# Splitting the score-maxima preparation between ScalarE and VectorE, and moving the routing running sums from VectorE to GpSimd

A Trainium2 kernel in raw Bass, reviewed for correctness before it was run.

## The reference

~~~python
import numpy as np
import jax
import jax.numpy as jnp
def _softmax(x, axis=-1):
    return jax.nn.softmax(x, axis=axis)
def _gelu(x):
    return jax.nn.gelu(x, approximate=True)
def _silu(x):
    return jax.nn.silu(x)
def _sigmoid(x):
    return jax.nn.sigmoid(x)
def _layernorm(x, axis=-1, eps=1e-05):
    m = jnp.mean(x, axis=axis, keepdims=True)
    v = jnp.var(x, axis=axis, keepdims=True)
    return (x - m) / jnp.sqrt(v + eps)
def _scatter_add(tgt, idx, src, axis=0):
    return tgt.at[idx].add(src)
def _segment_sum(src, seg, n):
    return jax.ops.segment_sum(src, seg, n)
kernel_name = 'mk_flamingo_gated_d1_seqx_r8_0f966a'
def setup_inputs(seed: int=0):
    np.random.seed(seed)
    _w = jnp.asarray
    def _rec_inputs():
        import jax
        import jax.numpy as jnp
        _rk = jax.random.key(seed)
        x = -0.0002928 + 1 * jax.random.normal(jax.random.fold_in(_rk, 1), (8, 256, 128), jnp.float32)
        _lenS = 256 - jax.random.randint(jax.random.fold_in(_rk, 7), (8,), 0, max(1, 256 // 4) + 1, jnp.int32)
        _lenS2 = 64 - jax.random.randint(jax.random.fold_in(_rk, 8), (8,), 0, max(1, 64 // 4) + 1, jnp.int32)
        _ctx_1024P = jax.random.normal(jax.random.fold_in(_rk, 11), (8, 16, 128), jnp.float32)
        _ctx_1024c = jax.random.dirichlet(jax.random.fold_in(_rk, 511), 0.3 * jnp.ones((16,), jnp.float32), (8, 64))
        _ctx_1024t = jnp.einsum('bsk,bkd->bsd', _ctx_1024c, _ctx_1024P)
        _ctx_1024t = _ctx_1024t * jax.lax.rsqrt(jnp.mean(jnp.square(_ctx_1024t)) + 1e-12) * 0.953939
        ctx_1024 = 0.000227908 + 0.99994 * (_ctx_1024t + 0.3 * jax.random.normal(jax.random.fold_in(_rk, 611), (8, 64, 128), jnp.float32))
        _g = jax.random.normal(jax.random.fold_in(_rk, 9001), (2, 1), jnp.float32)
        _g = jnp.sign(_g) * jnp.maximum(jnp.abs(_g), 1.0) + (_g == 0) * 1.0
        g_xattn = _g[0]
        g_ffn = _g[1]
        return (x, ctx_1024, g_xattn, g_ffn)
    x, ctx_1024, g_xattn, g_ffn = _rec_inputs()
    def _L0_xattn_setup():
        import jax, jax.numpy as jnp
        import numpy as np
        HEADS = 16
        key = jax.random.key(seed)
        ks = jax.random.split(key, 6)
        b, n, m, dim = (2, 256, 64, 128)
        s = dim ** (-0.5)
        return {'x': jax.random.normal(ks[0], (b, n, dim), jnp.float32), 'mem': jax.random.normal(ks[1], (b, m, dim), jnp.float32), 'Wq': jax.random.normal(ks[2], (dim, dim), jnp.float32) * s, 'Wkv': jax.random.normal(ks[3], (dim, 2 * dim), jnp.float32) * s, 'Wout': jax.random.normal(ks[4], (dim, dim), jnp.float32) * s, 'bout': jnp.zeros((dim,), jnp.float32)}
    _L0_xattn_all = _L0_xattn_setup()
    _L0_xattn_in = {k: v for k, v in _L0_xattn_all.items() if k in ('Wq', 'Wkv', 'Wout', 'bout')}
    del _L0_xattn_all
    def _L0_ffn_setup():
        import jax, jax.numpy as jnp
        import numpy as np
        D = 128
        H = 512
        E = 8
        TOPK = 2
        CAP_F = 1.25
        key = jax.random.key(seed)
        ks = jax.random.split(key, 6)
        sc = 0.02
        return {'x': jax.random.normal(ks[0], (4, 256, D), jnp.float32), 'Wg': jax.random.normal(ks[1], (D, E), jnp.float32) * sc, 'bg': jnp.zeros((E,), jnp.float32), 'W1': jax.random.normal(ks[2], (E, D, H), jnp.float32) * sc, 'W2': jax.random.normal(ks[3], (E, D, H), jnp.float32) * sc, 'W3': jax.random.normal(ks[4], (E, H, D), jnp.float32) * sc}
    _L0_ffn_all = _L0_ffn_setup()
    _L0_ffn_in = {k: v for k, v in _L0_ffn_all.items() if k in ('Wg', 'bg', 'W1', 'W2', 'W3')}
    del _L0_ffn_all
    return {'x': x, 'ctx_1024': ctx_1024, 'g_xattn': g_xattn, 'g_ffn': g_ffn, 'L0_xattn_Wq': _L0_xattn_in['Wq'], 'L0_xattn_Wkv': _L0_xattn_in['Wkv'], 'L0_xattn_Wout': _L0_xattn_in['Wout'], 'L0_xattn_bout': _L0_xattn_in['bout'], 'L0_ffn_Wg': _L0_ffn_in['Wg'], 'L0_ffn_bg': _L0_ffn_in['bg'], 'L0_ffn_W1': _L0_ffn_in['W1'], 'L0_ffn_W2': _L0_ffn_in['W2'], 'L0_ffn_W3': _L0_ffn_in['W3']}
def reference(x, ctx_1024, g_xattn, g_ffn, L0_xattn_Wq, L0_xattn_Wkv, L0_xattn_Wout, L0_xattn_bout, L0_ffn_Wg, L0_ffn_bg, L0_ffn_W1, L0_ffn_W2, L0_ffn_W3):
    import jax
    import jax.numpy as jnp
    def _L0_xattn_ref(x, mem, Wq, Wkv, Wout, bout):
        import jax, jax.numpy as jnp
        import numpy as np
        HEADS = 16
        b, n, dim = x.shape
        h = HEADS
        d = dim // h
        scale = d ** (-0.5)
        mem_len = mem.shape[1]
        q = x @ Wq
        xc = jnp.concatenate((mem, x), axis=1)
        kv = xc @ Wkv
        k, v = jnp.split(kv, 2, axis=-1)
        def to_heads(t):
            bb, nn, _ = t.shape
            return t.reshape(bb, nn, h, d).transpose(0, 2, 1, 3)
        q, k, v = (to_heads(q), to_heads(k), to_heads(v))
        dots = jnp.einsum('bhid,bhjd->bhij', q, k) * scale
        j = dots.shape[-1]
        i_idx = jnp.arange(n)[:, None]
        j_idx = jnp.arange(j)[None, :]
        mask = j_idx > i_idx + mem_len
        dots = jnp.where(mask[None, None], -jnp.inf, dots)
        attn = jax.nn.softmax(dots, axis=-1)
        out = jnp.einsum('bhij,bhjd->bhid', attn, v)
        out = out.transpose(0, 2, 1, 3).reshape(b, n, dim)
        return out @ Wout + bout
    def _L0_ffn_ref(x, Wg, bg, W1, W2, W3):
        import jax, jax.numpy as jnp
        import numpy as np
        D = 128
        H = 512
        E = 8
        TOPK = 2
        CAP_F = 1.25
        b, s, d = x.shape
        xt = x.reshape(-1, d)
        T = xt.shape[0]
        capacity = int(T / E * CAP_F)
        gate_logits = xt @ Wg + bg
        top_v, top_i = jax.lax.top_k(gate_logits, TOPK)
        expert_label = jax.nn.one_hot(top_i, E, dtype=xt.dtype).sum(axis=1)
        seq = jnp.cumsum(expert_label, axis=0) * expert_label
        valid = (seq > 0) & (seq <= capacity)
        slot = (seq - 1.0).astype(jnp.int32)
        flat_idx = jnp.where(valid, jnp.arange(E, dtype=jnp.int32)[None, :] * capacity + slot, E * capacity)
        src = jnp.broadcast_to(xt[:, None, :], (T, E, d)).reshape(-1, d)
        buf = jnp.zeros((E * capacity + 1, d), xt.dtype).at[flat_idx.reshape(-1)].set(src)
        disp = buf[:-1].reshape(E, capacity, d)
        h = jax.nn.silu(jnp.einsum('ecd,edh->ech', disp, W1)) * jnp.einsum('ecd,edh->ech', disp, W2)
        out = jnp.einsum('ech,ehd->ecd', h, W3)
        out_flat = jnp.concatenate([out.reshape(E * capacity, d), jnp.zeros((1, d), xt.dtype)], axis=0)
        all_expert_output = out_flat[flat_idx]
        sel = jnp.take_along_axis(all_expert_output, top_i[:, :, None], axis=1)
        routing_w = jax.nn.softmax(top_v, axis=-1)
        y = (routing_w[:, :, None] * sel).sum(axis=1)
        return y.reshape(b, s, d)
    x = x + jnp.tanh(g_xattn[0]) * _L0_xattn_ref(_layernorm(x, axis=-1), ctx_1024, L0_xattn_Wq, L0_xattn_Wkv, L0_xattn_Wout, L0_xattn_bout)
    x = x + jnp.tanh(g_ffn[0]) * _L0_ffn_ref(_layernorm(x, axis=-1), L0_ffn_Wg, L0_ffn_bg, L0_ffn_W1, L0_ffn_W2, L0_ffn_W3)
    return x
_drawn_inputs = setup_inputs
def setup_inputs(seed=0):
    import zlib
    import numpy as np
    out = dict(_drawn_inputs(seed))
    spreads = {'L0_xattn_bout': (0.0, 0.1), 'L0_ffn_bg': (0.0, 0.8)}
    factors = {'L0_ffn_Wg': 8.0, 'L0_ffn_W1': 8.0, 'L0_ffn_W2': 8.0, 'L0_ffn_W3': 8.0}
    for name, (base, spread) in spreads.items():
        noise = np.random.default_rng([zlib.crc32(name.encode()), seed]).standard_normal(out[name].shape)
        drawn = base * np.exp(spread * noise) if base else spread * noise
        out[name] = jnp.asarray(drawn.astype(out[name].dtype))
    for name, factor in factors.items():
        out[name] = (out[name] * factor).astype(out[name].dtype)
    return out
~~~

## The kernel before

This version passed the check below.

Parts that the change does not touch are left out, as marked.

~~~python
import concourse.bass as bass
from concourse import mybir
from contextlib import ExitStack
def flamingo_gated_block(nc, x, ctx, g_xattn, g_ffn, wq, wk, wv, wout, bout, wg, bg, w1, w2, w3,
                         slots_dram, answers_dram, out):
    fp32, bf16 = mybir.dt.float32, mybir.dt.bfloat16
    i32, u32 = mybir.dt.int32, mybir.dt.uint32
    ALU = mybir.AluOpType
    ACT = mybir.ActivationFunctionType
    AX = mybir.AxisListType
    B, N, D = x.shape
    M = ctx.shape[1]
    HEADS, HD = 16, 8
    PAIRS = HEADS // 2
    UP = 4
    UNITS = 2 * B
    KEYS = M + N
    T = B * N
    TILES = T // 128
    GROUPS = ((0, 1), (1, 1), (2, 2), (4, 2), (6, 2))
    GROUP_OF = [g for g, (_, n) in enumerate(GROUPS) for _ in range(n)]
    STORES = B // 2
    E, _, H = w1.shape
    HC = H // 128
    TOPK = 2
    CAP = int(T / E * 1.25)
    SLOTS = E * CAP
    ST_TILES = (CAP + 127) // 128
    LAST = CAP - 128 * (ST_TILES - 1)
    SCALE = float(HD) ** -0.5
    RPD = 8
    ROWS = (0, 1, 2, 4, 5, 6)
    FIXED = 3
    QPART = (0, 0, 0, 1, 1, 2)
    KPART = (0, 1, 2, 0, 1, 0)
    VB = 18
    VBLKS = 3 * PAIRS * 2
    VW = 32
    C_ID, C_IDX, C_W, C_MEAN, C_RSTD = D, D + 1, D + 3, D + 5, D + 7
    ROW = D + 8
    NEVER = 1 << 22
    MASKED = -1e30
    CLEAR = 5
    EPS = 1e-5
    es = ExitStack()
    with es:
        def sb(name, shape, dt=fp32):
            return es.enter_context(nc.sbuf_tensor(name, shape, dt))
        def sem(name):
            return es.enter_context(nc.semaphore(name))
        PS = es.enter_context(nc.psum_tensor("PS", [128, 8, 512], fp32))
# ... lines 52 to 187 left out
        q2_done = sem("q2_done")
        k2_done = sem("k2_done")
        q3_done = sem("q3_done")
        k3_done = sem("k3_done")
        v_done = sem("v_done")
        stack_in = [sem(f"stack_in{g}") for g in range(len(GROUPS))]
        s_ready = sem("s_ready")
        max_done = sem("max_done")
        split_done = sem("split_done")
        mT_ready = sem("mT_ready")
        mrow_done = sem("mrow_done")
        m_in = [sem(f"m_in{i}") for i in range(2)]
        st_ready = sem("st_ready")
        exp_done = sem("exp_done")
        sel_done = sem("sel_done")
        pv_done = sem("pv_done")
        ot_done = sem("ot_done")
        oT_ready = sem("oT_ready")
        rec_done = sem("rec_done")
# ... lines 207 to 234 left out
        xT_ready = sem("xT_ready")
        xT_done = sem("xT_done")
        h_ready = sem("h_ready")
        gate_done = sem("gate_done")
        hid_done = sem("hid_done")
        yo_ready = sem("yo_ready")
        yr_done = sem("yr_done")
        added = sem("added")
        stored = sem("stored")
        S_ROUTE = 7
        S_WTS = 5
        S_STAT = 2 * TILES
        N_CONSTS = 17
        EVERY, BATCHES = range(UNITS), range(B)
        SL = 16
        AT_S1 = (-32, -28, -24, -21)
        AT_MAX = (-28, -27, -23, -18)
        AT_SPLIT = -16
        AT_MT = -13
        AT_MROW = -11
        AT_S2 = (0, 4, 8, 11)
        AT_EXP = (2, 7, 10, 15)
        AT_SEL = (1, 14)
        AT_PV = (21, 22, 25, 27, 29)
        AT_OTS = 31
        AT_OT = 34
        AT_INV = 34
        AT_NORM = 35
        AT_ATTT = 39
        AT_ATTC = 41
        AT_PROJ = 41
        AT_X1 = 44
        AT_STAT = (49, 49)
        AT_RSTD = 49
        AT_H2T = 58
        AT_H2C = 59
        AT_LG = 60
        AT_TOP = (63, 63, 65, 65, 67, 72, 73, 79)
        AT_E01 = 70
        AT_POS = 78
        AT_DEST = (70, 79, 80, 81, 82)
        AT_SENT = (93, 95, 101, 103)
        LATE = B - 2
        LATE_TOP = tuple(3 * SL + 12 + i // 2 for i in range(8))
        LATE_E01 = 3 * SL + 14
        LATE_POS = 3 * SL + 15
        LATE_DEST = (3 * SL + 15, 4 * SL, 4 * SL + 1, 4 * SL + 1, 4 * SL + 2)
        SENT_OF = {B - 3: (83, 84, 85, 86), B - 2: (84, 85, 86, 87), B - 1: (72, 73, 74, 75)}
        APART = (B - 2, B - 1)
        FILLED = {(t, s): 2 for t in (UNITS - 2, UNITS - 1) for s in (0, 4, 8, 12)}
        FILLED.update({(UNITS, 0): 2, (UNITS, 4): 2, (UNITS + 1, 4): 2, (UNITS + 1, 8): 1, (UNITS + 1, 10): 2,
                       (UNITS + 2, 11): 2})
        def due(tick, slot, at):
            n = SL * tick + slot - at
            return n // SL if n % SL == 0 else None
        def batch_due(tick, slot, at, late_at=None):
            U = due(tick, slot, at)
            if U in EVERY and U % 2 and (late_at is None or U // 2 < LATE):
                return U // 2
            if late_at is not None:
                U = due(tick, slot, late_at)
# ... lines 296 to 298 left out
        O = PS[:, 6, 0:N]
        MT = PS[:, 6, N:2 * N]
        OT = PS[:, 7, 0:N].rearrange("p (t j c) -> p t j c", t=2, j=UP)
        MISC = PS[:, 7, N:2 * N]
        LOGITS = PS[:, 7, 0:2 * E].rearrange("p (t e) -> p t e", e=E)
        POS = PS[:, 7, 2 * E:4 * E].rearrange("p (t e) -> p t e", e=E)
        POS_LATE = PS[:, 3, 0:2 * E].rearrange("p (t e) -> p t e", e=E)
        PT_COLS = ((64, 320, 0), (320, 512, 64), (0, 64, 192))
# ... lines 307 to 343 left out
        def stacked(eng, g):
            eng.wait_ge(stack_in[g], 16 * (14 if g else 12))
        @block.sync
        def _(sp):
# ... lines 348 to 440 left out
        def _(pool):
            nc.gpsimd.memset(ident[:, :], 0.0).then_inc(consts, 1)
            pool.wait_ge(consts, 1)
            nc.gpsimd.affine_select(out=ident[:, :], in_=ident[:, :], compare_op=ALU.not_equal, fill=1.0, base=0,
                                    pattern=[[-1, 128]], channel_multiplier=1).then_inc(consts, 1)
# ... lines 446 to 448 left out
            def rstd_of(g):
                b0, n = GROUPS[g]
                t0, t1 = 2 * b0, 2 * (b0 + n)
                pool.wait_ge(stat, 2 * t1)
                nc.gpsimd.tensor_scalar(veps[:, t0:t1], mv[:, t0:t1, 1], 1.0, EPS, ALU.mult, ALU.add
                                        ).then_inc(eps_added, 1)
                pool.wait_ge(eps_added, g + 1)
                nc.gpsimd.tensor_tensor(rstd[:, t0:t1], veps[:, t0:t1], half[:, 0:t1 - t0], ALU.pow
                                        ).then_inc(rstd_ready, 1)
            def third_parts(b):
                pool.wait_ge(q2_done, b + 1)
                nc.gpsimd.tensor_tensor(qp[:, 2, b, :], rq[b % 3], qp[:, 1, b, :], ALU.subtract).then_inc(q3_done, 1)
                pool.wait_ge(k2_done, b + 1)
                nc.gpsimd.tensor_tensor(kp[:, 2, b, :], rk[b % 3], kp[:, 1, b, :], ALU.subtract).then_inc(k3_done, 1)
            rstd_of(0)
            nc.gpsimd.memset(maskb[:, :], 0.0).then_inc(consts, 1)
# ... lines 465 to 467 left out
            rstd_of(1)
            pool.wait_ge(vp_zeroed, 2)
            for par in range(2):
                nc.gpsimd.memset(vones(0, 128, 0, 0, par, 2), 1.0).then_inc(vp_set, 1)
            pool.wait_ge(vp_set, 2)
            for par in range(2):
                nc.gpsimd.memset(vones(64, 128, 0, 2, par, 1), 1.0).then_inc(vp_set, 1)
            pool.wait_ge(vp_set, 4)
            rstd_of(2)
            pool.wait_ge(consts, 7)
            for i, p0 in enumerate((0, 64)):
                if i:
                    pool.wait_ge(consts, 9)
                mv_, hv = maskb[p0:p0 + 64, :], halves[p0:p0 + 64, :, :]
                nc.gpsimd.affine_select(out=mv_, in_=mv_, compare_op=ALU.is_ge, fill=MASKED, base=0,
                                        pattern=[[-1, 128]], channel_multiplier=1).then_inc(consts, 1)
                nc.gpsimd.affine_select(out=hv, in_=hv, compare_op=ALU.not_equal, fill=1.0, base=0,
                                        pattern=[[64, 2], [-1, 128]], channel_multiplier=1).then_inc(consts, 1)
            pool.wait_ge(consts, 11)
            third_parts(0)
            rstd_of(3)
# ... lines 489 to 500 left out
            nc.gpsimd.iota(blank[:, :, D:D + 1].bitcast(i32), pattern=[[0, CLEAR], [0, 1]], base=NEVER,
                           channel_multiplier=0).then_inc(consts, 1)
            pool.wait_ge(small_in, 16 * 7)
            pool.wait_ge(tanh_done, 1)
            nc.gpsimd.tensor_scalar(bb[:, :], bb[:, :], tgx[:, 0:1], None, ALU.mult).then_inc(bias_scaled, 1)
            def add_bias(b):
                if b == 0:
                    pool.wait_ge(bias_scaled, 1)
                    pool.wait_ge(xn_ready, B)
                bv = bb[:, :]
                xv = beside(b, 0, D)
# ... lines 512 to 514 left out
            def clear_slots(n):
                if n == 0:
                    pool.wait_ge(consts, N_CONSTS)
                nc.gpsimd.dma_start(slots.rearrange("(p n) c -> p n c", p=128)[:, CLEAR * n:CLEAR * n + CLEAR, :],
                                    blank[:, :, :]).then_inc(dram_zero, 16)
            def select(U, i):
                pool.wait_ge(exp_done, UP * U + UP // 2 * (i + 1))
                v = pt[:, U % 2, UP * i:UP * i + UP, :]
                last = v[:, :, 0:128].rearrange("p h (c q) -> p h c q", c=2)
# ... lines 524 to 526 left out
                nc.gpsimd.affine_select(out=mid, in_=mid, compare_op=ALU.is_ge, fill=0.0, base=0,
                                        pattern=[[0, UP], [1, 128]], channel_multiplier=-1).then_inc(sel_done, 1)
            def norm_batch(b):
                pool.wait_ge(stat, S_STAT + 4 * (b + 1))
                nc.gpsimd.tensor_scalar(veps2[:, b % 2, :], beside(b, C_MEAN + 1, 1)[:, :, 0], 1.0, EPS, ALU.mult, ALU.add
                                        ).then_inc(eps_added, 1)
                pool.wait_ge(eps_added, len(GROUPS) + b + 1)
                nc.gpsimd.tensor_tensor(beside(b, C_RSTD, 1)[:, :, 0], veps2[:, b % 2, :], half[:, 0:2], ALU.pow
                                        ).then_inc(rstd_ready, 1)
            def send_rows(b, n):
                k, t = n // 2, n % 2
                if n == 0:
                    if b == 0:
                        pool.wait_ge(dram_zero, 16 * (SLOTS // 128 // CLEAR))
                    if b == APART[0]:
                        pool.wait_ge(ex_in[0], 32)
                        pool.wait_ge(ex_in[1], 32)
                    pool.wait_ge(dest_ready, b + 1)
                    pool.wait_ge(rstd_ready, len(GROUPS) + b + 1)
                nc.gpsimd.indirect_dma_start(
                    out=slots, out_offset=bass.IndirectOffsetOnAxis(
# ... lines 548 to 551 left out
            for tick in range(-1, UNITS + 7):
                for slot in range(SL):
                    if slot == 4 and tick + 1 in BATCHES:
                        add_bias(tick + 1)
                    if slot == 5 and 0 <= tick < SLOTS // 128 // CLEAR:
                        clear_slots(tick)
                    for i in range(2):
                        if (U := due(tick, slot, AT_SEL[i])) in EVERY:
                            select(U, i)
                    if (b := batch_due(tick, slot, AT_RSTD)) in BATCHES:
                        norm_batch(b)
                    for n in range(4):
                        for b in BATCHES:
                            if due(tick, slot, SENT_OF.get(b, AT_SENT)[n]) == 2 * b + 1:
                                send_rows(b, n)
            tokens = out.rearrange("b n d -> (b n) d")
            for e in range(E):
                if e == 0:
                    pool.wait_ge(stored, 16 * STORES)
                else:
                    pool.wait_ge(added, 16 * ST_TILES * e)
                for s in range(ST_TILES):
                    pool.wait_ge(yr_done, ST_TILES * e + s + 1)
                    n = 128 if s < ST_TILES - 1 else LAST
                    nc.gpsimd.indirect_dma_start(
                        out=tokens, out_offset=bass.IndirectOffsetOnAxis(
                            ap=ex[0:n, e, s, D:D + 1].bitcast(u32), axis=0),
                        in_=yr[0:n, e % 2, s, :], in_offset=None,
                        bounds_check=last_token, oob_is_err=False, compute_op=ALU.add).then_inc(added, 16)
        @block.scalar
        def _(act):
            act.dma_start(ctxs, ctx.rearrange("b m d -> (b m) d").rearrange("(t p) d -> p t d", p=128)
                          ).then_inc(ctx_in, 16)
            act.dma_start(wvs[:, :], wv).then_inc(w_in, 16)
            act.dma_start(xs[:, 4:8, 0:D], x_tiles(x)[:, 4:8, :]).then_inc(x_in[2], 16)
            act.wait_ge(zeros_set, 1)
            v0 = B // 2 * VBLKS * VB
            nz = (B * VBLKS * VB + VW - v0) // 16
            zv = zeros[:, 0:nz]
            nc.scalar.copy(vp[:, v0:].rearrange("p (a c) -> p a c", a=16),
                           bass.AP(tensor=zv.tensor, offset=zv.offset, ap=[zv.ap[0], [0, 16], [1, nz]])
                           ).then_inc(vp_zeroed, 1)
            act.wait_ge(ctxT_ready, 1)
            nc.scalar.copy(hcat[:, :, 0:M], PS[:, 7, :].rearrange("p (b m) -> p b m", m=M)).then_inc(ctxT_done, 1)
            def tokens_turned(b):
                act.wait_ge(tr_ready, b + 1)
                nc.scalar.copy(hcat[:, b, M:KEYS], PS[:, b % 2, 0:N]).then_inc(hT_ready, 1)
            tokens_turned(0)
            for b in range(B):
                act.wait_ge(q_ready, b + 1)
                nc.scalar.copy(qp[:, 0, b, :], PS[:, 2 + b % 2, 0:N]).then_inc(q1_done, 1)
                act.wait_ge(k_ready, b + 1)
                nc.scalar.copy(kp[:, 0, b, :], PS[:, 4 + b % 2, 0:KEYS]).then_inc(k1_done, 1)
                if b + 1 < B:
                    tokens_turned(b + 1)
                act.wait_ge(rq_done, b + 1)
                nc.scalar.copy(qp[:, 1, b, :], rq[b % 3]).then_inc(q2_done, 1)
                act.wait_ge(v_ready, b + 1)
                if b == 0:
                    act.wait_ge(vp_set, 4)
                v = PS[:, 6 + b % 2, :]
                nc.scalar.copy(vplaces(0, 128, b, 0, 2), v[:, 0:256].rearrange("p (g q d) -> p g q d", q=2, d=HD))
                nc.scalar.copy(vplaces(64, 128, b, 2, 1),
                               PS[64:128, 6 + b % 2, 256:384].rearrange("p (g q d) -> p g q d", q=2, d=HD)
                               ).then_inc(v_done, 1)
            act.wait_ge(small_in, 16 * 7)
            nc.scalar.activation(tgx[:, :], gx[:, :], ACT.Tanh)
            nc.scalar.activation(tgf[:, :], gf[:, :], ACT.Tanh).then_inc(tanh_done, 1)
            def maxima_row(U):
                act.wait_ge(mT_ready, U + 1)
                if U >= 2:
                    act.wait_ge(m_in[U % 2], 16 * (U // 2))
                nc.scalar.copy(mrow[0:4 * UP, U % 2, :], MT[0:4 * UP, :]).then_inc(mrow_done, 1)
            def exponentials(U, p):
                if p == 0 and U >= 2:
                    act.wait_ge(pv_done, U - 1)
                act.wait_ge(st_ready, UP * U + p + 1)
                nc.scalar.activation(pt[:, U % 2, 2 * p:2 * p + 2, :], PS[:, 4:6, :], ACT.Exp, scale=SCALE
                                     ).then_inc(exp_done, 1)
            def values_out(V):
                act.wait_ge(pv_done, V + 1)
                if V == 0:
                    act.wait_ge(q3_done, B)
                    act.wait_ge(k3_done, B)
                if V >= 2:
                    act.wait_ge(oT_ready, V - 1)
                nc.scalar.copy(ots[:, V % 2, :], O).then_inc(ot_done, 1)
            def attention_out(b):
                act.wait_ge(attT_ready, b + 1)
                if b >= 1:
                    act.wait_ge(y_ready, b)
                nc.scalar.copy(attT, MISC).then_inc(attT_done, 1)
            def tokens_turned_again(b):
                act.wait_ge(h2T_ready, b + 1)
                nc.scalar.copy(h2t, MISC).then_inc(h2T_done, 1)
            for tick in range(-1, UNITS + 7):
                for slot in range(SL):
                    for p in range(UP):
                        if (U := due(tick, slot, AT_EXP[p])) in EVERY:
                            exponentials(U, p)
                    if (U := due(tick, slot, AT_MROW)) in EVERY:
                        maxima_row(U)
                    if (U := due(tick, slot, AT_OTS)) in EVERY:
                        values_out(U)
                    if (b := batch_due(tick, slot, AT_ATTC)) in BATCHES:
                        attention_out(b)
                    if (b := batch_due(tick, slot, AT_H2C)) in BATCHES:
                        tokens_turned_again(b)
                    if (b := batch_due(tick, slot, AT_E01, LATE_E01)) in BATCHES:
                        act.wait_ge(d01_ready, b + 1)
                        nc.scalar.activation(e01[:, :], d01[:, :], ACT.Exp).then_inc(e01_done, 1)
                        if b == B - 1:
                            nc.scalar.activation(gate[:, 0, 0:1], tgf[:, :], ACT.Silu)
            def tokens_in(e):
                act.wait_ge(xT_ready, e + 1)
                if e >= 2:
                    act.wait_ge(h_ready, HC * (e - 1))
                nc.scalar.copy(xT[:, e % 2, :], PS[:, e % 2, 0:CAP]).then_inc(xT_done, 1)
            tokens_in(0)
            for e in range(E):
                for c in range(HC):
                    n = HC * e + c
                    if c == HC - 1 and e + 1 < E:
                        tokens_in(e + 1)
                    act.wait_ge(h_ready, n + 1)
                    if n >= 2:
                        act.wait_ge(hid_done, n - 1)
                    nc.scalar.activation(gate[:, n % 2, :], PS[:, 2 + n % 2, 0:CAP], ACT.Silu).then_inc(gate_done, 1)
        @block.vector
        def _(dve):
# ... lines 682 to 727 left out
            nc.vector.tensor_copy(identb[:, :], ident[:, :])
            nc.vector.memset(run[:, 0, :], 0.0).then_inc(cast, 1)
            for b in range(B):
                parts(b)
# ... lines 732 to 734 left out
                if b == 0:
                    stats_of(4)
            def maxima(U, p):
                n = UP * U + p
                dve.wait_ge(s_ready, n + 1)
                a = 2 * (n % 2)
                nc.vector.tensor_reduce(mx[:, U % 2, 0, 2 * p:2 * p + 2], PS[:, a:a + 2, 0:192], axis=AX.X, op=ALU.max)
                nc.vector.tensor_reduce(mx[:, U % 2, 1, 2 * p:2 * p + 2], PS[:, a:a + 2, 192:512], axis=AX.X,
                                        op=ALU.max).then_inc(max_done, 1)
            def split_maxima(U, step):
                m = mx[:, U % 2, :, :].rearrange("p t (g q) -> p t q g", q=2)
                if step == 0:
                    dve.wait_ge(max_done, UP * (U + 1))
                    if U >= 2:
                        dve.wait_ge(mT_ready, U - 1)
                    nc.vector.tensor_copy(mxb[:, U % 2, :, :, 0, :], m).then_inc(split_done, 1)
                if step == 1:
                    dve.wait_ge(split_done, 2 * U + 1)
                    nc.vector.tensor_tensor(mxb[:, U % 2, :, :, 1, :], m, mxb[:, U % 2, :, :, 0, :], ALU.subtract
                                            ).then_inc(split_done, 1)
            def invert(V):
                dve.wait_ge(oT_ready, V + 1)
                nc.vector.reciprocal(rec[:, :, :, :], OT[:, :, :, HD:2 * HD + 2:HD + 1]).then_inc(rec_done, 1)
            def normalize(V):
                b, g0 = V // 2, UP * (V % 2)
                dve.wait_ge(rec_done, V + 1)
                if b >= 2 and V % 2 == 0:
                    dve.wait_ge(attT_ready, b - 1)
                for t in range(2):
# ... lines 764 to 770 left out
            def tokens_norm(b, step):
                base = S_STAT + 4 * b
                if step == 0:
# ... lines 774 to 778 left out
                    nc.vector.scalar_tensor_tensor(v, MISC.rearrange("p (t d) -> p t d", t=2), tgx[:, 0:1], v,
                                                   ALU.mult, ALU.add).then_inc(x1_done, 1)
                if step == 1:
                    dve.wait_ge(x1_done, b + 1)
# ... lines 783 to 788 left out
            def top_two(b, step):
                r = S_ROUTE * b
                if step == 0:
                    dve.wait_ge(lg_ready, b + 1)
                    dve.wait_ge(rstd_ready, len(GROUPS) + b + 1)
                    for t in range(2):
                        c = nc.vector.scalar_tensor_tensor(lg[:, t, :], LOGITS[:, t, :],
                                                           xs[:, 2 * b + t, C_RSTD:C_RSTD + 1], bg2[:, t, :],
                                                           ALU.mult, ALU.add)
                    c.then_inc(route, 1)
                if step == 1:
                    dve.wait_ge(route, r + 1)
                    for t in range(2):
                        c = nc.vector.max(top[:, t, :], lg[:, t, :])
                    c.then_inc(route, 1)
                if step == 2:
                    dve.wait_ge(route, r + 2)
                    for t in range(2):
                        c = nc.vector.max_index(topi[:, t, :], top[:, t, :], lg[:, t, :])
                    c.then_inc(route, 1)
                    nc.vector.tensor_tensor(d01[:, :], top[:, :, 1], top[:, :, 0], ALU.subtract).then_inc(d01_ready, 1)
                if step == 3:
                    dve.wait_ge(route, r + 3)
                    nc.vector.tensor_copy(beside(b, C_IDX, TOPK), topi[:, :, 0:TOPK]).then_inc(route, 1)
                if step == 4:
                    if b == 0:
                        dve.wait_ge(consts, N_CONSTS)
                    dve.wait_ge(route, r + 4)
                    iv = beside(b, C_IDX, TOPK)
                    nc.vector.tensor_tensor(oh[:, :, :].rearrange("p (t k) e -> p t k e", k=TOPK),
                                            iotak[:, :, :].rearrange("p (t k) e -> p t k e", k=TOPK),
                                            bass.AP(tensor=iv.tensor, offset=iv.offset,
                                                    ap=[iv.ap[0], [ROW, 2], [1, TOPK], [0, E]]),
                                            ALU.is_equal).then_inc(route, 1)
                if step == 5:
                    dve.wait_ge(route, r + 5)
                    ov = oh[:, :, :].rearrange("p (t k) e -> p t k e", k=TOPK)
                    if b >= 2:
                        dve.wait_ge(pos_ready, b - 1)
                    nc.vector.tensor_tensor(lab[:, b % 2, :, :], ov[:, :, 0, :], ov[:, :, 1, :], ALU.add
                                            ).then_inc(lab_ready, 1)
                    if b == B - 1:
                        rows_apart(b)
                if step == 6:
                    dve.wait_ge(lab_ready, b + 1)
                    nc.vector.tensor_tensor(run1[:, :], run[:, b % 2, :], lab[:, b % 2, 0, :], ALU.add
                                            ).then_inc(route, 1)
                if step == 7:
                    dve.wait_ge(route, r + 6)
                    if b >= 1:
                        dve.wait_ge(pos_ready, b)
                    nc.vector.tensor_tensor(run[:, (b + 1) % 2, :], run1[:, :], lab[:, b % 2, 1, :], ALU.add
                                            ).then_inc(route, 1)
            def tokens_norm_again(e, s):
                n = 128 if s < ST_TILES - 1 else LAST
                if s == 0:
                    dve.wait_ge(ex_in[e], 32)
                nc.vector.tensor_scalar(ex[0:n, e, s, 0:D], ex[0:n, e, s, 0:D], ex[0:n, e, s, C_MEAN:C_MEAN + 1],
                                        ex[0:n, e, s, C_RSTD:C_RSTD + 1], ALU.subtract, ALU.mult).then_inc(xh_done, 1)
            def rows_apart(b):
                if b == APART[0]:
                    dve.wait_ge(st_ready, UP * UNITS)
                for t in range(2):
                    xv = xs[:, 2 * b + t, :]
                    nc.vector.tensor_scalar(xl[:, APART.index(b), t, :], xv[:, 0:D], xv[:, C_MEAN:C_MEAN + 1],
                                            xv[:, C_RSTD:C_RSTD + 1], ALU.subtract, ALU.mult).then_inc(xl_done, 1)
            def places_apart(b):
                i = APART.index(b)
# ... lines 857 to 867 left out
            def destinations(b, step):
                wr = S_WTS * b
                if step == 0:
                    dve.wait_ge(e01_done, b + 1)
                    nc.vector.tensor_scalar(s01[:, :], e01[:, :], 1.0, None, ALU.add).then_inc(wts_done, 1)
                if step == 1:
                    dve.wait_ge(wts_done, wr + 1)
                    nc.vector.reciprocal(beside(b, C_W, 1)[:, :, 0], s01[:, :]).then_inc(wts_done, 1)
                    dve.wait_ge(pos_ready, b + 1)
                    pv = positions_at(b)
                    nc.vector.tensor_tensor(ohp[:, :, :].rearrange("p (t k) e -> p t k e", k=TOPK),
# ... lines 879 to 882 left out
                if step == 2:
                    dve.wait_ge(wts_done, wr + 3)
                    nc.vector.tensor_tensor(beside(b, C_W + 1, 1)[:, :, 0], beside(b, C_W, 1)[:, :, 0], e01[:, :], ALU.mult)
                    nc.vector.tensor_reduce(posk[:, :], ohp[:, :, :], axis=AX.X, op=ALU.add).then_inc(wts_done, 1)
                if step == 3:
                    dve.wait_ge(wts_done, wr + 4)
# ... lines 889 to 897 left out
                    nc.vector.scalar_tensor_tensor(dest[:, b % 2, :], slotf[:, :], -1.0, over[:, :], ALU.add, ALU.add
                                                   ).then_inc(dest_ready, 1)
                    if b == B - 1:
                        places_apart(b)
            for tick in range(-4, UNITS + 7):
                for slot in range(SL):
                    if tick == -1 and slot == 13:
                        dve.wait_ge(wg_mean, 1)
                        nc.vector.tensor_tensor(wgc[:, :], wgs[:, :], PS[:, 5, 0:E], ALU.subtract).then_inc(wgc_done, 1)
                    for step in range(2):
                        if (U := due(tick, slot, AT_SPLIT + step)) in EVERY:
                            split_maxima(U, step)
                    for p in range(UP):
                        if (U := due(tick, slot, AT_MAX[p])) in EVERY:
                            maxima(U, p)
                    if (U := due(tick, slot, AT_INV)) in EVERY:
                        invert(U)
                    if (U := due(tick, slot, AT_NORM)) in EVERY:
                        normalize(U)
                    if (b := batch_due(tick, slot, AT_X1)) in BATCHES:
                        tokens_norm(b, 0)
                    for step in range(2):
                        if (b := batch_due(tick, slot, AT_STAT[step])) in BATCHES:
                            tokens_norm(b, step + 1)
                    if (tick, slot) == (UNITS + 1, 6):
                        places_apart(B - 2)
                    if (tick, slot) == (UNITS + 2, 5):
                        for n in range(ST_TILES):
                            tokens_norm_again(0, n)
                    for step in range(8):
                        if (b := batch_due(tick, slot, AT_TOP[step], LATE_TOP[step])) in BATCHES:
                            top_two(b, step)
                    for step in range(5):
                        if (b := batch_due(tick, slot, AT_DEST[step], LATE_DEST[step])) in BATCHES:
                            destinations(b, step)
            def gated(e, c):
                n = HC * e + c
                dve.wait_ge(gate_done, n + 1)
                nc.vector.tensor_tensor(hid[:, e % 2, c, :], PS[:, 4 + n % 2, 0:CAP], gate[:, n % 2, :],
# ... lines 937 to 949 left out
            def weighted(e, s):
                if s == 0:
                    dve.wait_ge(wt_done, 3 * e + 3)
                    if e >= 2:
                        dve.wait_ge(added, 16 * ST_TILES * (e - 1))
                dve.wait_ge(yo_ready, ST_TILES * e + s + 1 if e == E - 1 else ST_TILES * (e + 1))
                n = 128 if s < ST_TILES - 1 else LAST
                nc.vector.tensor_scalar(yr[0:n, e % 2, s, :], answers(e, s, n), wt[0:n, e % 2, 2, s:s + 1],
# ... lines 958 to 982 left out
        def _(pe):
# ... lines 984 to 1022 left out
            def scores(U, p):
# ... lines 1024 to 1027 left out
                if n >= 2:
                    pe.wait_ge(max_done, n - 1)
                a = 2 * (n % 2)
                heads = []
# ... lines 1032 to 1078 left out
                c0, c1, q0 = PT_COLS[chunk]
                for par in ((0,), (1,), (0,), (1,), (0, 1))[step]:
                    for j in range(UP):
                        c = nc.tensor.matmul(O[VW * j:VW * j + VW, q0:N], vblock(b, chunk, g0 + j, par),
                                             pt[:, V % 2, 2 * j + par, c0:c1],
                                             start=(chunk == 0 and par == 0), stop=(chunk == 2 and par == 1))
                if step == 4:
                    c.then_inc(pv_done, 1)
            def maxima_t(U):
                pe.wait_ge(split_done, 2 * (U + 1))
                if U == 0:
                    pe.wait_ge(v_done, B)
                if U >= 1:
                    pe.wait_ge(mrow_done, U)
                if U >= 3:
                    pe.wait_ge(ot_done, U - 2)
                for t in range(2):
                    cols = slice(128 * t, 128 * t + 128)
                    c = nc.tensor.matmul(MT[0:4 * UP, cols],
                                         mxb[:, U % 2, t, :, :, :].rearrange("p q c g -> p (q c g)"), identb[:, :],
                                         start=True, stop=True)
                c.then_inc(mT_ready, 1)
            def turn_values(V):
                pe.wait_ge(ot_done, V + 1)
# ... lines 1103 to 1108 left out
                if V % 2 and V >= 3:
                    pe.wait_ge(route, S_ROUTE * ((V - 3) // 2) + 1)
                for t in range(2):
                    c = nc.tensor.transpose(PS[:, 7, 128 * t:128 * t + 128], ots[:, V % 2, 128 * t:128 * t + 128],
# ... lines 1113 to 1134 left out
                pe.wait_ge(h2T_done, b + 1)
                for t in range(2):
                    c = nc.tensor.matmul(LOGITS[:, t, :], h2t[:, 128 * t:128 * t + 128], wgc[:, :],
                                         start=True, stop=True)
                c.then_inc(lg_ready, 1)
            def positions(b):
                if b == 0:
                    pe.wait_ge(consts, N_CONSTS)
                pe.wait_ge(lab_ready, b + 1)
                pe.wait_ge(route, S_ROUTE * b)
                if b < LATE:
                    pe.wait_ge(x1_done, b + 2)
                elif b > LATE:
                    pe.wait_ge(wts_done, S_WTS * (b - 1) + 3)
                else:
                    pe.wait_ge(max_done, UP * UNITS)
                pos = positions_at(b)
                if b == B - 1:
                    pe.wait_ge(at_done, 1)
# ... lines 1154 to 1157 left out
                nc.tensor.matmul(pos[:, 1, :], ones[:, :], cur[:, 0, :], start=False, stop=False)
                nc.tensor.matmul(pos[:, 1, :], ones[:, :], rn, start=False, stop=True).then_inc(pos_ready, 1)
            pe.wait_ge(consts, 11)
            pe.wait_ge(cast, 1)
            pe.wait_ge(fixed_set, 2)
            pe.wait_ge(rq_done, B)
# ... lines 1164 to 1176 left out
            for tick in range(-4, UNITS + 7):
                for slot in range(SL):
# ... lines 1179 to 1189 left out
                    if (tick, slot) in FILLED:
                        if (tick, slot) == (UNITS - 2, 0):
                            pe.wait_ge(max_done, UP * UNITS)
                        keep_active(1, FILLED[tick, slot])
                    if (U := due(tick, slot, AT_MT)) in EVERY:
# ... lines 1195 to 1276 left out
def kernel(x, ctx_1024, g_xattn, g_ffn, L0_xattn_Wq, L0_xattn_Wkv, L0_xattn_Wout, L0_xattn_bout,
# ... lines 1278 to 1290 left out
    for name, a in ins.items():
        a = _np.ascontiguousarray(a)
        arrays[f"in_{name}"] = a
        args[name] = nc.dram_tensor(f"in_{name}", a.shape, _mybir.dt.from_np(a.dtype), kind="ExternalInput").ap()
    fp32 = _mybir.dt.float32
    args["slots_dram"] = nc.dram_tensor("slots", (8 * 320, 130), fp32, kind="Internal").ap()
    args["answers_dram"] = nc.dram_tensor("answers", (2 * 2048, 128), fp32, kind="Internal").ap()
    args["out"] = nc.dram_tensor("out_0", (8, 256, 128), fp32, kind="ExternalOutput").ap()
# ... lines 1299 to 1302 left out
~~~

## The change

The change takes work off VectorE, which carries the maxima, the normalisation and the routing. The bf16 upper half of each unit's score maxima is now cast by ScalarE in `upper_parts`, and VectorE only subtracts it in `lower_parts`. The per-expert running label sums move to GpSimd in `running_sums`, and the last batch's unused update is dropped. New semaphores `upper_done` and `run_done` carry the handoffs, and `S_ROUTE` falls from 7 to 5 to match.

~~~diff
--- before.py
+++ after.py
@@ -193,8 +193,10 @@
         stack_in = [sem(f"stack_in{g}") for g in range(len(GROUPS))]
         s_ready = sem("s_ready")
         max_done = sem("max_done")
         split_done = sem("split_done")
+        upper_done = sem("upper_done")
+        run_done = sem("run_done")
         mT_ready = sem("mT_ready")
         mrow_done = sem("mrow_done")
         m_in = [sem(f"m_in{i}") for i in range(2)]
         st_ready = sem("st_ready")
@@ -240,17 +242,18 @@
         yo_ready = sem("yo_ready")
         yr_done = sem("yr_done")
         added = sem("added")
         stored = sem("stored")
-        S_ROUTE = 7
+        S_ROUTE = 5
         S_WTS = 5
         S_STAT = 2 * TILES
         N_CONSTS = 17
         EVERY, BATCHES = range(UNITS), range(B)
         SL = 16
         AT_S1 = (-32, -28, -24, -21)
         AT_MAX = (-28, -27, -23, -18)
-        AT_SPLIT = -16
+        AT_UPPER = -17
+        AT_LOWER = -15
         AT_MT = -13
         AT_MROW = -11
         AT_S2 = (0, 4, 8, 11)
         AT_EXP = (2, 7, 10, 15)
@@ -269,14 +272,16 @@
         AT_H2T = 58
         AT_H2C = 59
         AT_LG = 60
         AT_TOP = (63, 63, 65, 65, 67, 72, 73, 79)
+        AT_RUN = 74
         AT_E01 = 70
         AT_POS = 78
         AT_DEST = (70, 79, 80, 81, 82)
         AT_SENT = (93, 95, 101, 103)
         LATE = B - 2
         LATE_TOP = tuple(3 * SL + 12 + i // 2 for i in range(8))
+        LATE_RUN = 3 * SL + 15
         LATE_E01 = 3 * SL + 14
         LATE_POS = 3 * SL + 15
         LATE_DEST = (3 * SL + 15, 4 * SL, 4 * SL + 1, 4 * SL + 1, 4 * SL + 2)
         SENT_OF = {B - 3: (83, 84, 85, 86), B - 2: (84, 85, 86, 87), B - 1: (72, 73, 74, 75)}
@@ -532,8 +537,19 @@
                                         ).then_inc(eps_added, 1)
                 pool.wait_ge(eps_added, len(GROUPS) + b + 1)
                 nc.gpsimd.tensor_tensor(beside(b, C_RSTD, 1)[:, :, 0], veps2[:, b % 2, :], half[:, 0:2], ALU.pow
                                         ).then_inc(rstd_ready, 1)
+            def running_sums(b):
+                pool.wait_ge(lab_ready, b + 1)
+                if b == 0:
+                    pool.wait_ge(cast, 1)
+                else:
+                    pool.wait_ge(run_done, 2 * b)
+                    pool.wait_ge(pos_ready, b)
+                nc.gpsimd.tensor_tensor(run1[:, :], run[:, b % 2, :], lab[:, b % 2, 0, :], ALU.add).then_inc(run_done, 1)
+                pool.wait_ge(run_done, 2 * b + 1)
+                nc.gpsimd.tensor_tensor(run[:, (b + 1) % 2, :], run1[:, :], lab[:, b % 2, 1, :], ALU.add
+                                        ).then_inc(run_done, 1)
             def send_rows(b, n):
                 k, t = n // 2, n % 2
                 if n == 0:
                     if b == 0:
@@ -559,8 +575,10 @@
                         if (U := due(tick, slot, AT_SEL[i])) in EVERY:
                             select(U, i)
                     if (b := batch_due(tick, slot, AT_RSTD)) in BATCHES:
                         norm_batch(b)
+                    if (b := batch_due(tick, slot, AT_RUN, LATE_RUN)) in BATCHES[:-1]:
+                        running_sums(b)
                     for n in range(4):
                         for b in BATCHES:
                             if due(tick, slot, SENT_OF.get(b, AT_SENT)[n]) == 2 * b + 1:
                                 send_rows(b, n)
@@ -643,10 +661,18 @@
                 nc.scalar.copy(attT, MISC).then_inc(attT_done, 1)
             def tokens_turned_again(b):
                 act.wait_ge(h2T_ready, b + 1)
                 nc.scalar.copy(h2t, MISC).then_inc(h2T_done, 1)
+            def upper_parts(U):
+                act.wait_ge(max_done, UP * (U + 1))
+                if U >= 2:
+                    act.wait_ge(mT_ready, U - 1)
+                nc.scalar.copy(mxb[:, U % 2, :, :, 0, :], mx[:, U % 2, :, :].rearrange("p t (g q) -> p t q g", q=2)
+                               ).then_inc(upper_done, 1)
             for tick in range(-1, UNITS + 7):
                 for slot in range(SL):
+                    if (U := due(tick, slot, AT_UPPER)) in EVERY:
+                        upper_parts(U)
                     for p in range(UP):
                         if (U := due(tick, slot, AT_EXP[p])) in EVERY:
                             exponentials(U, p)
                     if (U := due(tick, slot, AT_MROW)) in EVERY:
@@ -740,19 +766,13 @@
                 a = 2 * (n % 2)
                 nc.vector.tensor_reduce(mx[:, U % 2, 0, 2 * p:2 * p + 2], PS[:, a:a + 2, 0:192], axis=AX.X, op=ALU.max)
                 nc.vector.tensor_reduce(mx[:, U % 2, 1, 2 * p:2 * p + 2], PS[:, a:a + 2, 192:512], axis=AX.X,
                                         op=ALU.max).then_inc(max_done, 1)
-            def split_maxima(U, step):
+            def lower_parts(U):
                 m = mx[:, U % 2, :, :].rearrange("p t (g q) -> p t q g", q=2)
-                if step == 0:
-                    dve.wait_ge(max_done, UP * (U + 1))
-                    if U >= 2:
-                        dve.wait_ge(mT_ready, U - 1)
-                    nc.vector.tensor_copy(mxb[:, U % 2, :, :, 0, :], m).then_inc(split_done, 1)
-                if step == 1:
-                    dve.wait_ge(split_done, 2 * U + 1)
-                    nc.vector.tensor_tensor(mxb[:, U % 2, :, :, 1, :], m, mxb[:, U % 2, :, :, 0, :], ALU.subtract
-                                            ).then_inc(split_done, 1)
+                dve.wait_ge(upper_done, U + 1)
+                nc.vector.tensor_tensor(mxb[:, U % 2, :, :, 1, :], m, mxb[:, U % 2, :, :, 0, :], ALU.subtract
+                                        ).then_inc(split_done, 1)
             def invert(V):
                 dve.wait_ge(oT_ready, V + 1)
                 nc.vector.reciprocal(rec[:, :, :, :], OT[:, :, :, HD:2 * HD + 2:HD + 1]).then_inc(rec_done, 1)
             def normalize(V):
@@ -824,22 +844,13 @@
                     dve.wait_ge(route, r + 5)
                     ov = oh[:, :, :].rearrange("p (t k) e -> p t k e", k=TOPK)
                     if b >= 2:
                         dve.wait_ge(pos_ready, b - 1)
+                        dve.wait_ge(run_done, 2 * (b - 1))
                     nc.vector.tensor_tensor(lab[:, b % 2, :, :], ov[:, :, 0, :], ov[:, :, 1, :], ALU.add
                                             ).then_inc(lab_ready, 1)
                     if b == B - 1:
                         rows_apart(b)
-                if step == 6:
-                    dve.wait_ge(lab_ready, b + 1)
-                    nc.vector.tensor_tensor(run1[:, :], run[:, b % 2, :], lab[:, b % 2, 0, :], ALU.add
-                                            ).then_inc(route, 1)
-                if step == 7:
-                    dve.wait_ge(route, r + 6)
-                    if b >= 1:
-                        dve.wait_ge(pos_ready, b)
-                    nc.vector.tensor_tensor(run[:, (b + 1) % 2, :], run1[:, :], lab[:, b % 2, 1, :], ALU.add
-                                            ).then_inc(route, 1)
             def tokens_norm_again(e, s):
                 n = 128 if s < ST_TILES - 1 else LAST
                 if s == 0:
                     dve.wait_ge(ex_in[e], 32)
@@ -903,11 +914,10 @@
                 for slot in range(SL):
                     if tick == -1 and slot == 13:
                         dve.wait_ge(wg_mean, 1)
                         nc.vector.tensor_tensor(wgc[:, :], wgs[:, :], PS[:, 5, 0:E], ALU.subtract).then_inc(wgc_done, 1)
-                    for step in range(2):
-                        if (U := due(tick, slot, AT_SPLIT + step)) in EVERY:
-                            split_maxima(U, step)
+                    if (U := due(tick, slot, AT_LOWER)) in EVERY:
+                        lower_parts(U)
                     for p in range(UP):
                         if (U := due(tick, slot, AT_MAX[p])) in EVERY:
                             maxima(U, p)
                     if (U := due(tick, slot, AT_INV)) in EVERY:
@@ -923,9 +933,9 @@
                         places_apart(B - 2)
                     if (tick, slot) == (UNITS + 2, 5):
                         for n in range(ST_TILES):
                             tokens_norm_again(0, n)
-                    for step in range(8):
+                    for step in range(6):
                         if (b := batch_due(tick, slot, AT_TOP[step], LATE_TOP[step])) in BATCHES:
                             top_two(b, step)
                     for step in range(5):
                         if (b := batch_due(tick, slot, AT_DEST[step], LATE_DEST[step])) in BATCHES:
@@ -1084,9 +1094,9 @@
                                              start=(chunk == 0 and par == 0), stop=(chunk == 2 and par == 1))
                 if step == 4:
                     c.then_inc(pv_done, 1)
             def maxima_t(U):
-                pe.wait_ge(split_done, 2 * (U + 1))
+                pe.wait_ge(split_done, U + 1)
                 if U == 0:
                     pe.wait_ge(v_done, B)
                 if U >= 1:
                     pe.wait_ge(mrow_done, U)
@@ -1140,9 +1150,9 @@
             def positions(b):
                 if b == 0:
                     pe.wait_ge(consts, N_CONSTS)
                 pe.wait_ge(lab_ready, b + 1)
-                pe.wait_ge(route, S_ROUTE * b)
+                pe.wait_ge(run_done, 2 * b)
                 if b < LATE:
                     pe.wait_ge(x1_done, b + 2)
                 elif b > LATE:
                     pe.wait_ge(wts_done, S_WTS * (b - 1) + 3)
~~~

## The check

The check is the build for the chip, then a run in the instruction-level simulator with its race detector on. The run must end, and the outputs must be finite and agree with the reference within bounds. The ways it can end:

A. it passes
B. a data race: two accesses to the same memory (SBUF, PSUM or DRAM) that nothing orders, a PSUM bank conflict among them
C. a semaphore race: a wait that different increments can meet, or an increment or clear that is not ordered with a wait and can change what the wait sees
D. deadlock or hang: instructions wait on each other for ever, whether the build finds the cycle, the simulator stops, or the run times out
E. NaN or inf turns up in an output or on the way
F. wrong values: finite, but they differ from the reference by more than the check allows
G. a read of memory that was never written or still holds another tile's data, or an access out of bounds
H. the build refuses the kernel: no space, an operand or instruction that the hardware rules do not allow, or a check of the builder such as low-precision accumulation
I. the chip stops the program with an error

## The review, before the run

**Trips of the new ScalarE step (highest risk).** `due(tick, slot, at)` returns U only when `SL*tick + slot - at` equals 16·U. With `AT_UPPER = -17`, unit 0 needs 16·tick + slot = -17, which is tick -2, slot 15.

The ScalarE loop is `for tick in range(-1, UNITS + 7)`. Its first match is tick -1, slot 15: -16 + 15 + 17 = 16, so U = 1. `upper_parts(0)` is therefore never emitted. The scalar block is shown in full and has no call outside the loop. The old ScalarE steps all fit this range; the earliest, `AT_MROW = -11`, lands at tick -1, slot 5.

The VectorE and TensorE loops start at -4, so their unit 0 steps do exist:
- VectorE runs `lower_parts(0)` at -15 (tick -1, slot 1). It waits on `dve.wait_ge(upper_done, U + 1)`, that is `upper_done >= 1`.
- TensorE runs `maxima_t(0)` at -13 and waits on `split_done >= 1`, which only `lower_parts` raises.
- ScalarE runs `maxima_row(0)` at -11 and waits on `mT_ready >= 1`, which only `maxima_t` raises.
- The first `upper_done` increment is in `upper_parts(1)` at tick -1, slot 15, after `maxima_row(0)` in ScalarE's program order.

The chain closes: ScalarE waits for TensorE, TensorE for VectorE, and VectorE for a later ScalarE instruction.

Without `maxima_row(0)` it would still close. `upper_parts(1)` needs `max_done >= 8`, and VectorE issues `maxima(1, p)` at -12 to -2, behind the blocked `lower_parts(0)`. The total is also short: 15 increments against `lower_parts(15)` waiting for 16.

**`mx` and `mxb` ordering, had every trip existed.** `upper_parts` waits `max_done >= 4(U+1)`, so all eight reductions are in. For U >= 2 it waits `mT_ready >= U-1`, so TensorE has finished reading that half of `mxb`. `lower_parts` inherits both through `upper_done`. `maxima(U+2)` follows `lower_parts(U)` on VectorE, so ScalarE's read of `mx` precedes the rewrite. `split_done` now counts one per unit and `pe.wait_ge(split_done, U + 1)` agrees.

**`run`, `run1`, `lab`.** `running_sums(b)` waits `lab_ready >= b+1`. It then waits `cast >= 1` for the zeroed `run[:, 0]`, or `run_done >= 2b` for the previous sum. `pos_ready >= b` covers TensorE's last read of the `run` half being rewritten. The second add waits `run_done >= 2b+1`, which also covers GpSimd's unsynchronised cores. VectorE's rewrite of `lab` for b >= 2 waits `pos_ready >= b-1` and `run_done >= 2(b-1)`, so both readers of batch b-2 are finished.

**`run_done` counts.** `BATCHES[:-1]` gives b = 0 to 6, hence 14 increments. `positions(7)` waits for 14. The skipped last update has no reader.

**`route` counts.** Steps 0 to 4 give one increment each, five per batch. Step 5 waits r+5, and `turn_values` waits `S_ROUTE*k + 1`, the next batch's step 0. These fit the new constant.

**GpSimd schedule.** For early batches `running_sums(b)` falls at 32b+90 and the labels at 32b+88. `positions(b-1)` falls at 32b+62, before it. For b = 6 the late point is 271, the labels are at 270 and `positions(5)` is at 254. No cycle appears here, and GpSimd's loop range covers these positive times.

**Operands and numerics.** `run`, `run1` and `lab` are used as SBUF tensors, so GpSimd meets no PSUM operand. The cast and the subtract keep the same views as before. The label sums are small integers and do not change by moving engine. No races, bad reads or non-finite values stand out ahead of the stall.

**Least trusted place.** `AT_UPPER = -17` against the ScalarE loop's start at tick -1. The Trainium skill's page on debugging hangs lists unsatisfiable semaphore waits among the usual causes of a hang; this is one.

Chances: A 2%, B 1%, C 1%, D 94%, E 0.5%, F 0.5%, G 0.5%, H 0.4%, I 0.1%.

Forecast: D

## The result

The version deadlocked.

~~~text
DeadlockException: Deadlock detected!
simulate(): machine quiescent with 26 timeline(s) still parked — deadlock:
  core 0 I-124: parked on SemWait { wait: SyncWait { sync_type: semaphore, id: 148, ant_name: Some("mrow_done"), wait_mode: sem_ge_imm, wait_value: Some(1), wait_reg: None }, receive_overhead_ns: 0 }
  core 0 I-1413: parked on SemWait { wait: SyncWait { sync_type: semaphore, id: 145, ant_name: Some("upper_done"), wait_mode: sem_ge_imm, wait_value: Some(1), wait_reg: None }, receive_overhead_ns: 7 }
  core 0 I-1415: parked on DeviceAcquire { device: Engine { engine: DVE, component: WAIT_STAGE }, role: OTHER, parts: DeviceParts { mask: 65535, mode: 0 } }
  core 0 I-1416: parked on DeviceAcquire { device: Engine { engine: DVE, component: WAIT_STAGE }, role: OTHER, parts: DeviceParts { mask: 65535, mode: 0 } }
  core 0 I-1418: parked on DeviceAcquire { device: Engine { engine: DVE, component: WAIT_STAGE }, role: OTHER, parts: DeviceParts { mask: 65535, mode: 0 } }
  core 0 I-1419: parked on DeviceAcquire { device: Engine { engine: DVE, component: WAIT_STAGE }, role: OTHER, parts: DeviceParts { mask: 65535, mode: 0 } }
  core 0 I-1421: parked on DeviceAcquire { device: Engine { engine: DVE, component: WAIT_STAGE }, role: OTHER, parts: DeviceParts { mask: 65535, mode: 0 } }
  core 0 I-1422: parked on DeviceAcquire { device: Engine { engine: DVE, component: WAIT_STAGE }, role: OTHER, parts: DeviceParts { mask: 65535, mode: 0 } }
  core 0 I-1424: parked on DeviceAcquire { device: Engine { engine: DVE, component: WAIT_STAGE }, role: OTHER, parts: DeviceParts { mask: 65535, mode: 0 } }
  core 0 I-1426: parked on DeviceAcquire { device: Engine { engine: DVE, component: WAIT_STAGE }, role: OTHER, parts: DeviceParts { mask: 65535, mode: 0 } }
  core 0 I-1432: parked on DeviceAcquire { device: Engine { engine: DVE, component: ISSUE_QUEUE }, role: OTHER, parts: DeviceParts { mask: 65535, mode: 0 } }
  core 0 I-2468: parked on SemWait { wait: SyncWait { sync_type: semaphore, id: 144, ant_name: Some("split_done"), wait_mode: sem_ge_imm, wait_value: Some(1), wait_reg: None }, receive_overhead_ns: 12 }
  core 0 I-409: parked on SemWait { wait: SyncWait { sync_type: semaphore, id: 152, ant_name: Some("exp_done"), wait_mode: sem_ge_imm, wait_value: Some(2), wait_reg: None }, receive_overhead_ns: 35 }
  core 0 I-410: parked on DeviceAcquire { device: Engine { engine: Pool, component: WAIT_STAGE }, role: OTHER, parts: DeviceParts { mask: 65535, mode: 0 } }
  core 0 I-411: parked on DeviceAcquire 
~~~

## The repair

A later version passed the same check. Against the failing version:

~~~diff
--- before.py
+++ after.py
@@ -662,19 +662,19 @@
             def tokens_turned_again(b):
                 act.wait_ge(h2T_ready, b + 1)
                 nc.scalar.copy(h2t, MISC).then_inc(h2T_done, 1)
             def upper_parts(U):
                 act.wait_ge(max_done, UP * (U + 1))
                 if U >= 2:
                     act.wait_ge(mT_ready, U - 1)
                 nc.scalar.copy(mxb[:, U % 2, :, :, 0, :], mx[:, U % 2, :, :].rearrange("p t (g q) -> p t q g", q=2)
                                ).then_inc(upper_done, 1)
-            for tick in range(-1, UNITS + 7):
+            for tick in range(-4, UNITS + 7):
                 for slot in range(SL):
                     if (U := due(tick, slot, AT_UPPER)) in EVERY:
                         upper_parts(U)
                     for p in range(UP):
                         if (U := due(tick, slot, AT_EXP[p])) in EVERY:
                             exponentials(U, p)
                     if (U := due(tick, slot, AT_MROW)) in EVERY:
                         maxima_row(U)
                     if (U := due(tick, slot, AT_OTS)) in EVERY:
~~~

## Why

**The fault.** `AT_UPPER = -17` places unit 0's upper half at 16·tick + slot = -17, which is tick -2, slot 15. The ScalarE loop reads `for tick in range(-1, UNITS + 7)`, so it never visits tick -2. `due` returns 1 on the loop's first match, at tick -1, slot 15. `upper_parts` is emitted for U = 1 to 15, and `upper_parts(0)` does not exist. The VectorE and TensorE loops start at -4, so their unit 0 steps were emitted.

**Code order on each engine, in schedule positions 16·tick + slot.**
- VectorE: `maxima(0, p)` at -28 to -18, `lower_parts(0)` at -15, `maxima(1, p)` at -12 to -2.
- TensorE: `maxima_t(0)` at -13.
- ScalarE: `maxima_row(0)` at -11, then `upper_parts(1)` at -1.

**Who waits for whom.**
- `lower_parts(0)` waits `upper_done >= 1`. The first instruction that raises it is `upper_parts(1)`.
- `upper_parts(1)` comes after `maxima_row(0)` in ScalarE's program, and that waits `mT_ready >= 1`.
- `mT_ready` is first raised by `maxima_t(0)`, which waits `split_done >= 1`.
- `split_done` is first raised by `lower_parts(0)`, the blocked VectorE step.

A second path closes as well. `upper_parts(1)` needs `max_done >= 8`, and `maxima(1, p)` stands behind `lower_parts(0)` on VectorE.

**The message.** It shows `upper_done` parked at `wait_value: Some(1)` and `split_done` parked at `wait_value: Some(1)`. These values match `lower_parts(0)` and `maxima_t(0)`. The DVE instructions listed after the `upper_done` wait are parked on `WAIT_STAGE` and `ISSUE_QUEUE`, as expected of a queue behind one blocked instruction.

The wait on `exp_done` for 2 fits `select(0, 0)`, since 4·0 + 2·1 = 2. It lies downstream, because `exponentials(0, 0)` follows on ScalarE at position 2. The wait on `mrow_done` for 1 is also downstream; its waiting code is among the lines left out. The only printed wait on `mrow_done` for 1 is in `maxima_t(1)`, which stands behind the parked `maxima_t(0)` on TensorE and waits on `split_done` first.

**The repair.** One line changes: the ScalarE loop becomes `range(-4, UNITS + 7)`. Position -17 is now visited, so `upper_parts(0)` is emitted before `maxima_row(0)`. Its wait `max_done >= 4` is met by `maxima(0, p)`, the last of which stands at -18, ahead of `lower_parts(0)`. `upper_done` then reaches 16, which `lower_parts(15)` needs.

This cures the fault, because the missing producer now exists and no wait was weakened. The other ScalarE steps have offsets of -11 or later, so the added ticks give them a negative U and emit nothing more. Of the added ticks only -2 is used; a loop from -2 should serve as well (not run).

**Unrelated lines.** The repair leaves `running_sums`, `run_done`, `S_ROUTE = 5`, `AT_RUN`, the six-step `top_two` loop and the `positions` wait as they were, and the repaired version passed.

**Not settled.** The printed message breaks off before any line that can be tied to ScalarE, so its parking place at `maxima_row(0)` comes from the code. No run shows the variant without `maxima_row(0)`.

## On a chip

The same wait cycle would hang the chip, since no instruction able to raise `upper_done` can start and the execute would run into its timeout. This rests on the code's own wait and increment order, and on the Trainium skill's page on debugging hangs, which gives unsatisfiable semaphore waits as a cause; no chip run is shown.

## The review in hindsight

The review was right in letter and cause. The deciding step was evaluating `due` with the new offset for unit 0: -17 solved for tick and slot, then compared with ScalarE's own `range(-1, UNITS + 7)` rather than with the range of VectorE, where the work came from. "`upper_parts(0)` is therefore never emitted" follows from that alone.

It then closed the cycle through `maxima_row(0)` and checked that the count would fall short even otherwise, 15 increments against a wait for 16. Two of its predicted waits, `upper_done` and `split_done` at 1, appear in the message with those values. The ScalarE wait it named is not visible in the printed part. The one-line repair supports its finding that the `running_sums` half of the change was sound.

## What to carry to other kernels

When a scheduled step moves from one engine to another, check its first and last trip against the loop range of the engine that receives it, because each engine here has its own range and a step outside it vanishes without an error. Then count the increments actually emitted against the largest wait, and look at whether the first increment stands ahead of every wait that depends on it in its engine's program order. A step placed earlier than any the receiving engine had before deserves this check first.
